# Reworked filler scheduling in the main attention loop: scores and exponentials split, per-group output tokens, and a new picker for projection and output units

A Trainium2 kernel in raw Bass for eight cores, reviewed for correctness before it was run.

## The reference

~~~python
import numpy as np
import jax
import jax.numpy as jnp
def _softmax(x, axis=-1):
    return jax.nn.softmax(x, axis=axis)
def _gelu(x):
    return jax.nn.gelu(x, approximate=True)
def _silu(x):
    return jax.nn.silu(x)
def _sigmoid(x):
    return jax.nn.sigmoid(x)
def _layernorm(x, axis=-1, eps=1e-5):
    m = jnp.mean(x, axis=axis, keepdims=True)
    v = jnp.var(x, axis=axis, keepdims=True)
    return (x - m) / jnp.sqrt(v + eps)
def _scatter_add(tgt, idx, src, axis=0):
    return tgt.at[idx].add(src)
def _segment_sum(src, seg, n):
    return jax.ops.segment_sum(src, seg, n)
kernel_name = 'mk_prb_d1_jaxref_1024_7d342d'
def setup_inputs(seed: int = 0):
    np.random.seed(seed)
    _w = jnp.asarray
    def _L0_attn_setup():
        import jax, jax.numpy as jnp
        import numpy as np
        _PAIRS = [(0, 1), (0, 2), (0, 3), (1, 2), (1, 3), (2, 3)]
        _J6 = jnp.array([[0, 0, 0, 0, 0, 1], [0, 0, 0, 0, -1, 0], [0, 0, 0, 1, 0, 0], [0, 0, 1, 0, 0, 0], [0, -1, 0, 0, 0, 0], [1, 0, 0, 0, 0, 0]], dtype=jnp.float32)
        _SCALE = 6.0 ** (-0.5)
        def exterior(p1, p2):
            parts = [p1[..., i] * p2[..., j] - p1[..., j] * p2[..., i] for i, j in _PAIRS]
            L = jnp.stack(parts, axis=-1)
            n = jnp.maximum(jnp.linalg.norm(L, axis=-1, keepdims=True), 1e-12)
            return L / n
        key = jax.random.key(seed)
        ks = jax.random.split(key, 9)
        B, T, D, H = (2, 2048, 1024, 16)
        s = D ** (-0.5)
        return {'x': jax.random.normal(ks[0], (B, T, D), dtype=jnp.float32), 'W1_q': jax.random.normal(ks[1], (4 * H, D), dtype=jnp.float32) * s, 'W2_q': jax.random.normal(ks[2], (4 * H, D), dtype=jnp.float32) * s, 'W1_k': jax.random.normal(ks[3], (4 * H, D), dtype=jnp.float32) * s, 'W2_k': jax.random.normal(ks[4], (4 * H, D), dtype=jnp.float32) * s, 'W_v': jax.random.normal(ks[5], (D, D), dtype=jnp.float32) * s, 'b_v': jnp.zeros((D,), dtype=jnp.float32), 'W_out': jax.random.normal(ks[6], (D, D), dtype=jnp.float32) * s, 'b_out': jnp.zeros((D,), dtype=jnp.float32)}
    _L0_attn_in = _L0_attn_setup()
    def _L0_ffn_setup():
        import jax, jax.numpy as jnp
        import numpy as np
        OUT_FEATURES = 512
        IN_FEATURES = 512
        def _unfold_tt(G1, G2):
            W = jnp.einsum('abcd,cefg->abefdg', G1, G2)
            return W.reshape(OUT_FEATURES, IN_FEATURES)
        key = jax.random.key(seed)
        ks = jax.random.split(key, 5)
        std = np.sqrt(2.0 / IN_FEATURES).astype(np.float32)
        x = jax.random.normal(ks[0], (8, 4096, 2 * IN_FEATURES), dtype=jnp.float32)
        G1_R = jax.random.uniform(ks[1], (1, 32, 4, 32), jnp.float32, -std, std)
        G2_R = jax.random.uniform(ks[2], (4, 16, 1, 16), jnp.float32, -std, std)
        G1_I = jax.random.uniform(ks[3], (1, 32, 4, 32), jnp.float32, -std, std)
        G2_I = jax.random.uniform(ks[4], (4, 16, 1, 16), jnp.float32, -std, std)
        bias_real = jnp.zeros((OUT_FEATURES,), jnp.float32)
        bias_imag = jnp.zeros((OUT_FEATURES,), jnp.float32)
        return {'x': x, 'G1_R': G1_R, 'G2_R': G2_R, 'G1_I': G1_I, 'G2_I': G2_I, 'bias_real': bias_real, 'bias_imag': bias_imag}
    _L0_ffn_in = _L0_ffn_setup()
    _d = {
        "L0_attn_x": _L0_attn_in["x"],
        "L0_attn_W1_q": _L0_attn_in["W1_q"],
        "L0_attn_W2_q": _L0_attn_in["W2_q"],
        "L0_attn_W1_k": _L0_attn_in["W1_k"],
        "L0_attn_W2_k": _L0_attn_in["W2_k"],
        "L0_attn_W_v": _L0_attn_in["W_v"],
        "L0_attn_b_v": _L0_attn_in["b_v"],
        "L0_attn_W_out": _L0_attn_in["W_out"],
        "L0_attn_b_out": _L0_attn_in["b_out"],
        "L0_ffn_G1_R": _L0_ffn_in["G1_R"],
        "L0_ffn_G2_R": _L0_ffn_in["G2_R"],
        "L0_ffn_G1_I": _L0_ffn_in["G1_I"],
        "L0_ffn_G2_I": _L0_ffn_in["G2_I"],
        "L0_ffn_bias_real": _L0_ffn_in["bias_real"],
        "L0_ffn_bias_imag": _L0_ffn_in["bias_imag"],
    }
    _x0 = _d["L0_attn_x"]
    _d["L0_attn_x"] = jax.random.normal(jax.random.fold_in(jax.random.key(seed), 1), (32, 2048, 1024), dtype=_x0.dtype)
    del _x0
    return _d
def reference(L0_attn_x, L0_attn_W1_q, L0_attn_W2_q, L0_attn_W1_k, L0_attn_W2_k, L0_attn_W_v, L0_attn_b_v, L0_attn_W_out, L0_attn_b_out, L0_ffn_G1_R, L0_ffn_G2_R, L0_ffn_G1_I, L0_ffn_G2_I, L0_ffn_bias_real, L0_ffn_bias_imag):
    def _L0_attn_ref(x, W1_q, W2_q, W1_k, W2_k, W_v, b_v, W_out, b_out):
        import jax, jax.numpy as jnp
        import numpy as np
        _PAIRS = [(0, 1), (0, 2), (0, 3), (1, 2), (1, 3), (2, 3)]
        _J6 = jnp.array([[0, 0, 0, 0, 0, 1], [0, 0, 0, 0, -1, 0], [0, 0, 0, 1, 0, 0], [0, 0, 1, 0, 0, 0], [0, -1, 0, 0, 0, 0], [1, 0, 0, 0, 0, 0]], dtype=jnp.float32)
        _SCALE = 6.0 ** (-0.5)
        def exterior(p1, p2):
            parts = [p1[..., i] * p2[..., j] - p1[..., j] * p2[..., i] for i, j in _PAIRS]
            L = jnp.stack(parts, axis=-1)
            n = jnp.maximum(jnp.linalg.norm(L, axis=-1, keepdims=True), 1e-12)
            return L / n
        B, T, D = x.shape
        H = W1_q.shape[0] // 4
        d_head = D // H
        q1 = (x @ W1_q.T).reshape(B, T, H, 4)
        q2 = (x @ W2_q.T).reshape(B, T, H, 4)
        L_q = exterior(q1, q2)
        k1 = (x @ W1_k.T).reshape(B, T, H, 4)
        k2 = (x @ W2_k.T).reshape(B, T, H, 4)
        L_k = exterior(k1, k2)
        JL_k = L_k @ _J6.T
        scores = jnp.einsum('bqhc,bkhc->bhqk', L_q, JL_k) * _SCALE
        causal = jnp.tril(jnp.ones((T, T), dtype=bool))
        scores = jnp.where(causal, scores, -jnp.inf)
        attn = jax.nn.softmax(scores, axis=-1)
        v = (x @ W_v.T + b_v).reshape(B, T, H, d_head)
        out = jnp.einsum('bhqk,bkhd->bqhd', attn, v).reshape(B, T, D)
        return out @ W_out.T + b_out
    def _L0_ffn_ref(x, G1_R, G2_R, G1_I, G2_I, bias_real, bias_imag):
        import jax, jax.numpy as jnp
        import numpy as np
        OUT_FEATURES = 512
        IN_FEATURES = 512
        def _unfold_tt(G1, G2):
            W = jnp.einsum('abcd,cefg->abefdg', G1, G2)
            return W.reshape(OUT_FEATURES, IN_FEATURES)
        W_real = _unfold_tt(G1_R, G2_R)
        W_imag = _unfold_tt(G1_I, G2_I)
        x_real, x_imag = jnp.split(x, 2, axis=-1)
        out_real = x_real @ W_real.T - x_imag @ W_imag.T + bias_real
        out_imag = x_real @ W_imag.T + x_imag @ W_real.T + bias_imag
        return jnp.concatenate([out_real, out_imag], axis=-1)
    x = L0_attn_x
    xn = _layernorm(x, axis=-1)
    x = x + _L0_attn_ref(xn, L0_attn_W1_q, L0_attn_W2_q, L0_attn_W1_k, L0_attn_W2_k, L0_attn_W_v, L0_attn_b_v, L0_attn_W_out, L0_attn_b_out) + _L0_ffn_ref(xn, L0_ffn_G1_R, L0_ffn_G2_R, L0_ffn_G1_I, L0_ffn_G2_I, L0_ffn_bias_real, L0_ffn_bias_imag)
    return x
~~~

## The kernel before

This version passed the check below.

~~~python
import numpy as np
from collections import deque
from contextlib import ExitStack
import concourse.bass as bass
import concourse.mybir as mybir
from concourse.bass import AP
from concourse.bass_utils import run_bass_kernel_spmd
F32 = mybir.dt.float32
BF16 = mybir.dt.bfloat16
AF = mybir.ActivationFunctionType
OP = mybir.AluOpType
AX = mybir.AxisListType
NB = 4
T = 2048
D = 1024
H = 16
CH = 4
NCH = 4
RING = 20
SCALE = 6.0 ** (-0.5)
LN2 = 0.6931471805599453
COMP = [3, 2, 0, 1]
class Sem:
    def __init__(self, stack, nc, name):
        self.h = stack.enter_context(nc.semaphore(name))
        self.n = 0
        self.had = {}
    def inc(self, instr, k=1):
        instr.then_inc(self.h, k)
        self.n += k
        return self.n
    def wait(self, eng, n):
        if n > self.had.get(id(eng), 0):
            eng.wait_ge(self.h, n)
            self.had[id(eng)] = n
def view(t, off, dims, p0=0, np_=128):
    a = t[:]
    row = a.ap[0][0]
    return AP(a.tensor, a.offset + p0 * row + off, [[row, np_]] + [list(d) for d in dims])
def dview(a, off, dims):
    return AP(a.tensor, a.offset + off, [list(d) for d in dims])
def build(nb=NB):
    nc = bass.Bass("TRN2", target_bir_lowering=False, dynamic_dma_scratch_size=4096)
    def din(name, shape):
        return nc.dram_tensor(name, list(shape), F32, kind="ExternalInput").ap()
    x_d = din("x", [nb * T, D])
    wqk_d = din("wqkT", [D, 256])
    wv_d = din("wvT", [D, D])
    wo_d = din("woP", [D, D])
    bv_d = din("bvP", [128, 8])
    bout_d = din("bout", [D])
    bri_d = din("bri", [D])
    g1_d = din("g1x", [2, 32, 128])
    g2_d = din("g2x", [2, 16, 64])
    tri_d = din("c_tri", [128, 256])
    y_d = nc.dram_tensor("y", [nb * T, D], F32, kind="ExternalOutput").ap()
    st = ExitStack()
    def sb(name, cols, dtype):
        return st.enter_context(nc.sbuf_tensor(name, [128, cols], dtype))
    with st:
        wqk = sb("wqk", 8 * 256, BF16)
        wv = sb("wv", 8 * 1024, BF16)
        wo = sb("wo", 8 * 1024, BF16)
        wr = sb("wr", 4 * 512, BF16)
        wi = sb("wi", 4 * 512, BF16)
        wn = sb("wn", 4 * 512, BF16)
        xnT = [sb(f"xnT{i}", CH * 1024, BF16) for i in range(4)]
        vt = sb("vt", RING * 1024, BF16)
        fk = sb("fk", RING * 512, BF16)
        fq = [sb(f"fq{i}", 4 * 512, BF16) for i in range(2)]
        oT = [sb(f"oT{i}", 8 * 512, BF16) for i in range(2)]
        ex = [sb(f"ex{i}", 4 * 512, BF16) for i in range(3)]
        xst = [sb(f"xst{i}", D, F32) for i in range(3)]
        xb = [sb(f"xb{i}", D, F32) for i in range(2)]
        xnb = [sb(f"xnb{i}", D, BF16) for i in range(2)]
        fpad = sb("fpad", 2 * 1024, BF16)
        qks = sb("qks", 8 * 96, F32)
        ua = sb("ua", 4 * 96, F32)
        ub = sb("ub", 4 * 96, F32)
        n2 = sb("n2", 64, F32)
        rn = sb("rn", 64, F32)
        stat = [sb(f"stat{i}", 16, F32) for i in range(2)]
        rden = sb("rden", 512, F32)
        outb = sb("outb", D, F32)
        tri = sb("tri", 256, BF16)
        ones = sb("ones", 32, BF16)
        cvec = sb("cvec", 2, F32)
        bvs = sb("bvs", 8, F32)
        bvh = sb("bvh", 16, BF16)
        def ps(name, cols):
            return st.enter_context(nc.psum_tensor(name, [128, cols], F32))
        S = ps("S", 2048)
        OA = ps("OA", 512)
        OB = ps("OB", 512)
        DN = ps("DN", 512)
        F = ps("F", 512)
        def sem(name):
            return Sem(st, nc, "sem_" + name)
        tS, vS, sS, gS = sem("t"), sem("v"), sem("s"), sem("g")
        d_wqk, d_wo, d_c = sem("wqk"), sem("wo"), sem("c")
        d_wv = [sem(f"wv{i}") for i in range(2)]
        d_tri, d_g2, d_b = sem("tri"), sem("g2"), sem("b")
        d_x = [sem(f"x{i}") for i in range(3)]
        d_xt = [sem(f"xt{i}") for i in range(2)]
        d_f = sem("f")
        d_xb = [sem(f"xb{i}") for i in range(2)]
        d_y = [sem(f"y{i}") for i in range(2)]
        TE, VE, SE, GE, SY = nc.tensor, nc.vector, nc.scalar, nc.gpsimd, nc.sync
        NT = nb * T // 128
        NC = NT // CH
        f_free = [0]
        x_used = [0, 0, 0]
        xt_in = {}
        xnb_free = [None, None]
        xt_used = {}
        f_in = {}
        fpad_free = [None]
        v_in = {}
        o_in = {}
        o_used = {}
        q_used = [0, 0]
        kv_used = {}
        s_free = [0, 0]
        ex_free = [0, 0, 0]
        acc_free = [0, 0]
        xb_in = [0, 0]
        outb_in = [0]
        ffn_in = [0]
        def wait_for(eng, token):
            if token is not None:
                token[0].wait(eng, token[1])
        ident = tri[:, 128:256]
        d_tri.inc(GE.dma_start(tri[:], tri_d), 16)
        d_wqk.inc(GE.dma_start(view(wqk, 0, [[256, 8], [1, 256]]),
                               dview(wqk_d, 0, [[256, 128], [128 * 256, 8], [1, 256]])), 16)
        for half in range(2):
            for q in range(2):
                d_wv[half].inc(GE.dma_start(view(wv, q * 4096 + half * 512, [[1024, 4], [1, 512]]),
                                            dview(wv_d, q * 512 * 1024 + half * 512,
                                                  [[1024, 128], [128 * 1024, 4], [1, 512]])), 16)
        for q in range(4):
            d_wo.inc(GE.dma_start(view(wo, q * 2048, [[1024, 2], [1, 1024]]),
                                  dview(wo_d, q * 256 * 1024, [[1024, 128], [128 * 1024, 2], [1, 1024]])), 16)
        for i in range(3):
            d_x[i].inc(SY.dma_start(xst[i][:], x_d[i * 128:(i + 1) * 128, :]), 16)
        fb = vt[:].bitcast(F32)
        G1O, G2O, TERM = 8 * 512, 8 * 512 + 1024, 8 * 512 + 1536
        def fview(off, dims):
            return dview(fb, off, [list(fb.ap[0])] + dims)
        for ri in range(2):
            for j in range(4):
                d_g2.inc(SY.dma_start(fview(G1O + (ri * 4 + j) * 128, [[1, 128]]),
                                      dview(g1_d[ri], j * 8 * 128, [[128, 8], [0, 16], [1, 128]])), 16)
            d_g2.inc(SY.dma_start(fview(G2O + ri * 64, [[1, 64]]),
                                  dview(g2_d[ri], 0, [[0, 8], [64, 16], [1, 64]])), 16)
        d_c.inc(SY.dma_start(bvs[:], bv_d), 16)
        vS.inc(VE.memset(cvec[:, 0:1], 1e-5))
        vS.inc(VE.memset(cvec[:, 1:2], 20 * LN2))
        vS.inc(VE.memset(ones[:], 1.0))
        vS.inc(VE.memset(fpad[:], 0.0))
        consts = vS.n
        def load_x(t):
            s = t % 3
            if t >= 3:
                vS.wait(SY, x_used[s])
                d_x[s].inc(SY.dma_start(xst[s][:], x_d[t * 128:(t + 1) * 128, :]), 16)
        def ln_stats(t):
            s, q = t % 3, stat[t % 2]
            d_x[s].wait(VE, 16 * (t // 3 + 1))
            vS.inc(VE.bn_stats(q[:, 0:6], xst[s][:, 0:512]))
            vS.inc(VE.bn_stats(q[:, 6:12], xst[s][:, 512:1024]))
            vS.wait(VE, vS.n)
            return vS.inc(VE.bn_aggr(q[:, 12:14], q[:, 0:12]))
        def ln_rstd(t, stats):
            q = stat[t % 2]
            vS.wait(SE, max(stats, consts))
            sS.inc(SE.activation(q[:, 14:15], q[:, 13:14], AF.Ln, bias=cvec[:, 0:1]))
            sS.wait(SE, sS.n)
            return sS.inc(SE.activation(q[:, 15:16], q[:, 14:15], AF.Exp, scale=-0.5))
        def ln_apply(t, rstd, on_pe=False):
            s, q, u = t % 3, stat[t % 2], t % 2
            c = t // CH
            sS.wait(VE, rstd)
            wait_for(VE, xnb_free[u])
            x_used[s] = vS.inc(VE.tensor_scalar(xnb[u][:], xst[s][:], q[:, 12:13], q[:, 15:16],
                                                OP.subtract, OP.mult))
            if on_pe:
                transpose_x(t)
                return
            vS.wait(SY, x_used[s])
            if c >= 4:
                tS.wait(SY, xt_used[c - 4])
            dst = view(xnT[c % 4], (t % CH) * 1024, [[128, 8], [1, 128]])
            xt_in[t] = xnb_free[u] = (d_xt[u], d_xt[u].inc(SY.dma_start_transpose(dst, xnb[u][:]), 16))
        def transpose_pe(p, blocks):
            sS.wait(TE, s_free[p])
            d_tri.wait(TE, 16)
            for k, blk in enumerate(blocks):
                ins = TE.matmul(S[:, p * 1024 + k * 128:p * 1024 + (k + 1) * 128], blk, ident,
                                start=True, stop=True)
            return tS.inc(ins)
        def transpose_x(t):
            p, u = t % 2, t % 2
            vS.wait(TE, x_used[t % 3])
            mm = transpose_pe(p, [xnb[u][:, k * 128:(k + 1) * 128] for k in range(8)])
            xnb_free[u] = (tS, mm)
            tS.wait(SE, mm)
            o = (t % CH) * 1024
            s_free[p] = sS.inc(SE.activation(xnT[t // CH][:, o:o + 1024], S[:, p * 1024:(p + 1) * 1024],
                                             AF.Copy))
            xt_in[t] = (sS, sS.n)
        def transpose_features(t0):
            for j in range(2):
                t, p = t0 + j, j
                mm = transpose_pe(p, [fpad[:, j * 1024 + k * 128:j * 1024 + (k + 1) * 128] for k in range(8)])
                tS.wait(SE, mm)
                sS.inc(SE.activation(view(fq[0], t * 128, [[512, 4], [1, 128]]),
                                     view(S, p * 1024, [[128, 4], [1, 128]]), AF.Copy))
                s_free[p] = sS.inc(SE.activation(fk[:, t * 512:t * 512 + 512],
                                                 S[:, p * 1024 + 512:(p + 1) * 1024], AF.Copy))
            fpad_free[0] = (tS, mm)
            f_in[t0 // 2] = (sS, sS.n)
        def xnT_of(t, kc):
            o = (t % CH) * 1024 + kc * 128
            return xnT[(t // CH) % 4][:, o:o + 128]
        def evicted(n):
            f_free[0] = n
            background()
        def by_columns(lo, hi, stationary, moving, start, stop):
            for j in range(4):
                ins = TE.matmul(F[32 * j:32 * j + 32, lo:hi], stationary[:, 32 * j:32 * j + 32], moving,
                                start=start, stop=stop, tile_position=(0, 32 * j))
            return ins
        def qk_unit(c, p, on_pe=False):
            t0 = c * CH + 2 * p
            d_wqk.wait(TE, 16)
            vS.wait(TE, f_free[0])
            for j in range(2):
                wait_for(TE, xt_in[t0 + j])
                for kc in range(8):
                    ins = by_columns(j * 256, (j + 1) * 256, xnT_of(t0 + j, kc),
                                     wqk[:, kc * 256:(kc + 1) * 256], start=(kc == 0), stop=(kc == 7))
                    if (j, kc) == (1, 7):
                        tS.inc(ins)
                    yield 0.5
            while ext:
                ext.popleft()()
            tS.wait(VE, tS.n)
            vS.inc(VE.tensor_copy(view(qks, 0, [[96, 8], [1, 64]]), view(F, 0, [[64, 8], [1, 64]])))
            n = vS.inc(VE.tensor_copy(view(qks, 64, [[96, 8], [1, 32]]), view(F, 16, [[64, 8], [1, 32]])))
            ext.extend(exterior_pieces(t0, on_pe))
            evicted(n)
        def exterior_pieces(t0, on_pe=False):
            def plane(v, slot, n):
                return view(qks, v * 96 + slot * 16, [[192, 4], [1, n * 16]])
            def plane3(v, slot):
                return view(qks, v * 96 + slot * 16, [[192, 4], [16, 3], [1, 16]])
            def one3(v):
                return view(qks, v * 96, [[192, 4], [0, 3], [1, 16]])
            def first(t, half):
                return view(t, half * 48, [[96, 4], [1, 48]])
            def first3(t, half):
                return view(t, half * 48, [[96, 4], [16, 3], [1, 16]])
            def products():
                vS.wait(VE, f_tok)
                vS.inc(VE.tensor_tensor(first(ua, 0), plane(0, 2, 3), plane(1, 3, 3), OP.mult))
                vS.inc(VE.tensor_tensor(first(ub, 0), plane(0, 3, 3), plane(1, 2, 3), OP.mult))
                vS.inc(VE.tensor_tensor(first3(ua, 1), plane3(0, 1), one3(1), OP.mult))
                vS.inc(VE.tensor_tensor(first3(ub, 1), one3(0), plane3(1, 1), OP.mult))
            def squares():
                vS.wait(VE, vS.n)
                vS.inc(VE.tensor_tensor(ua[:], ua[:], ub[:], OP.subtract))
                vS.wait(VE, vS.n)
                vS.inc(VE.tensor_tensor(ub[:], ua[:], ua[:], OP.mult))
            got = []
            def norms():
                vS.wait(VE, vS.n)
                vS.inc(VE.tensor_reduce(view(n2, 0, [[16, 4], [1, 16]]),
                                        view(ub, 0, [[96, 4], [1, 16], [16, 6]]), AX.X, OP.add))
                vS.wait(VE, vS.n)
                vS.inc(VE.tensor_scalar(n2[:], n2[:], 1e-24, None, OP.max))
                got.append(vS.n)
            def rsqrt():
                vS.wait(SE, max(got[0], consts))
                sS.inc(SE.activation(rn[:], n2[:], AF.Ln, scale=2.0 ** 40))
                sS.wait(SE, sS.n)
                got.append(sS.inc(SE.activation(rn[:], rn[:], AF.Exp, scale=-0.5, bias=cvec[:, 1:2])))
            def scale():
                sS.wait(VE, got[1])
                wait_for(VE, fpad_free[0])
                def heads(off, n):
                    return (view(fpad, off, [[1024, 2], [32, 16], [1, n]]))
                def comps(off, n):
                    return view(ua, off, [[192, 2], [1, 16], [16, n]])
                def rnb(side, n):
                    return view(rn, side * 16, [[32, 2], [1, 16], [0, n]])
                vS.inc(VE.tensor_tensor(heads(0, 6), comps(0, 6), rnb(0, 6), OP.mult))
                vS.inc(VE.tensor_tensor(heads(512, 3), comps(96 + 48, 3), rnb(1, 3), OP.mult))
                vS.inc(VE.tensor_tensor(heads(515, 3), comps(96, 3), rnb(1, 3), OP.mult))
                c = t0 // CH
                if on_pe:
                    vS.wait(TE, vS.n)
                    transpose_features(t0)
                    return
                vS.wait(SY, vS.n)
                tS.wait(SY, q_used[c % 2])
                b = t0 // 16
                if b >= 1:
                    tS.wait(SY, kv_used[b - 1] if t0 % 16 >= CH else kv_used.get(b - 2, 0))
                for j in range(2):
                    t = t0 + j
                    d_f.inc(SY.dma_start_transpose(
                        view(fq[c % 2], (t % CH) * 128, [[512, 4], [1, 128]]),
                        fpad[:, j * 1024:j * 1024 + 512]), 16)
                    d_f.inc(SY.dma_start_transpose(
                        view(fk, (t % RING) * 512, [[128, 4], [1, 128]]),
                        fpad[:, j * 1024 + 512:j * 1024 + 1024]), 16)
                f_in[t0 // 2] = fpad_free[0] = (d_f, d_f.n)
            f_tok = vS.n
            def on_dve(piece):
                def run():
                    piece()
                    return True
                return run
            return [on_dve(products), on_dve(squares), on_dve(norms), rsqrt, on_dve(scale)]
        def v_unit(t, half):
            wait_for(TE, xt_in[t])
            d_wv[half].wait(TE, 32)
            vS.wait(TE, f_free[0])
            for kc in range(8):
                ins = by_columns(0, 512, xnT_of(t, kc),
                                 wv[:, kc * 1024 + half * 512:kc * 1024 + half * 512 + 512],
                                 start=(kc == 0), stop=(kc == 7))
                if kc == 7:
                    tS.inc(ins)
                yield 1.0
            tS.wait(VE, tS.n)
            b = t // 16
            if b >= 1:
                tS.wait(VE, kv_used[b - 1] if t % 16 >= CH else kv_used.get(b - 2, 0))
            if t == 2 * CH:
                gS.wait(VE, ffn_in[0])
            o = (t % RING) * 1024 + half * 512
            v_in[t, half] = vS.inc(VE.tensor_copy(vt[:, o:o + 512], F[:]))
            evicted(v_in[t, half])
        def load_xb(t):
            s = t % 2
            d_y[s].wait(SY, 16 * (t // 2))
            if t < 2:
                vS.wait(SY, outb_in[0])
            d_xb[s].inc(SY.dma_start(xb[s][:], x_d[t * 128:(t + 1) * 128, :]), 16)
            d_xb[s].wait(GE, d_xb[s].n)
            vS.wait(GE, outb_in[0])
            for h in range(2):
                gS.inc(GE.tensor_tensor(xb[s][:, h * 512:(h + 1) * 512], xb[s][:, h * 512:(h + 1) * 512],
                                        outb[:, h * 512:(h + 1) * 512], OP.add))
            xb_in[s] = gS.n
        def out_unit(t, half):
            c, s = t // CH, t % 2
            gS.wait(TE, ffn_in[0])
            vS.wait(TE, f_free[0])
            for kc in range(8):
                w = (wr, wi)[half] if kc < 4 else (wn, wr)[half]
                by_columns(0, 512, xnT_of(t, kc), w[:, (kc % 4) * 512:(kc % 4) * 512 + 512],
                           start=(kc == 0), stop=False)
                yield 1.0
            vS.wait(TE, o_in[c])
            d_wo.wait(TE, 64)
            for gs in range(8):
                o = gs * 512 + (t % CH) * 128
                ins = by_columns(0, 512, oT[c % 2][:, o:o + 128],
                                 wo[:, gs * 1024 + half * 512:gs * 1024 + half * 512 + 512],
                                 start=False, stop=(gs == 7))
                if gs == 7:
                    tS.inc(ins)
                yield 1.0
            tS.wait(VE, tS.n)
            xt_used[c] = o_used[c] = tS.n
            gS.wait(VE, xb_in[s])
            cols = slice(half * 512, half * 512 + 512)
            n = vS.inc(VE.tensor_tensor(xb[s][:, cols], F[:], xb[s][:, cols], OP.add))
            if half == 1:
                vS.wait(SY, vS.n)
                d_y[s].inc(SY.dma_start(y_d[t * 128:(t + 1) * 128, :], xb[s][:]), 16)
                if t + 2 < NT:
                    later.append(lambda: load_xb(t + 2))
            evicted(n)
        def ffn_weights():
            d_g2.wait(GE, d_g2.n)
            for ri in range(2):
                for j in range(4):
                    for c in range(4):
                        a = fview(G1O + (ri * 4 + j) * 128 + c * 32, [[1, 32], [0, 16]])
                        b = fview(G2O + ri * 64 + c * 16, [[0, 32], [1, 16]])
                        if c > 0:
                            gS.inc(GE.tensor_tensor(fview(TERM + 512, [[16, 32], [1, 16]]), a, b, OP.mult))
                            gS.wait(GE, gS.n)
                            dst = fview(TERM, [[1, 512]]) if c < 3 else (wr, wi)[ri][:, j * 512:(j + 1) * 512]
                            gS.inc(GE.tensor_tensor(dst, fview(TERM, [[1, 512]]), fview(TERM + 512, [[1, 512]]),
                                                    OP.add))
                        else:
                            gS.inc(GE.tensor_tensor(fview(TERM, [[16, 32], [1, 16]]), a, b, OP.mult))
                        gS.wait(GE, gS.n)
            ffn_in[0] = gS.inc(GE.tensor_scalar(wn[:], wi[:], -1.0, None, OP.mult))
        def bias_unit():
            d_c.wait(VE, 16)
            vS.inc(VE.tensor_copy(bvh[:, 0:8], bvs[:]))
            vS.wait(VE, vS.n)
            vS.inc(VE.tensor_tensor(bvh[:, 8:16], bvs[:], bvh[:, 0:8], OP.subtract))
            vS.wait(VE, vS.n)
            vS.inc(VE.tensor_copy(view(vt, 18 * 1024, [[128, 16], [1, 128]]), view(bvh, 0, [[1, 16], [0, 128]])))
            tok = vS.n
            for s, src in enumerate((bout_d, bri_d)):
                d_b.inc(SY.dma_start(xb[s][:], dview(src, 0, [[0, 128], [1, 1024]])), 16)
            d_wo.wait(TE, 64)
            vS.wait(TE, tok)
            for half in range(2):
                vS.wait(TE, f_free[0])
                for k in range(16):
                    ins = TE.matmul(F[:], vt[:, 18 * 1024 + k * 128:18 * 1024 + k * 128 + 128],
                                    wo[:, (k % 8) * 1024 + half * 512:(k % 8) * 1024 + half * 512 + 512],
                                    start=(k == 0), stop=(k == 15))
                    if k == 15:
                        tS.inc(ins)
                    yield 1.0
                cols = slice(half * 512, half * 512 + 512)
                d_b.wait(VE, 32)
                vS.inc(VE.tensor_tensor(outb[:, cols], xb[0][:, cols], xb[1][:, cols], OP.add))
                tS.wait(VE, tS.n)
                vS.wait(VE, vS.n)
                evicted(vS.inc(VE.tensor_tensor(outb[:, cols], F[:], outb[:, cols], OP.add)))
            outb_in[0] = vS.n
            load_xb(0)
            load_xb(1)
        def shape(c, kt):
            return max(kt - 4 * (c % NCH), 0) * 128
        def in_pairs(c, kt):
            return c % NCH >= 2 and shape(c, kt) < 256
        def scores(i, c, g, kt, m0, heads):
            b, w = c // NCH, c % NCH
            t = 16 * b + kt
            off = shape(c, kt)
            pairs = range(m0 // 2, (m0 + heads) // 2)
            sS.wait(TE, max(s_free[p] for p in pairs))
            wait_for(TE, f_in[max(t // 2, (16 * b + 4 * w + 3) // 2)])
            for m in range(m0, m0 + heads):
                o = (t % RING) * 512 + g * 128
                ins = TE.matmul(S[:, m * 512 + off:(m + 1) * 512],
                                fk[32 * m:32 * m + 6, o:o + 128],
                                fq[c % 2][32 * m:32 * m + 6, g * 512 + off:(g + 1) * 512],
                                start=True, stop=True, tile_position=(32 * m, 0))
            q_used[c % 2] = tS.inc(ins)
            tS.wait(SE, tS.n)
            tS.wait(SE, ex_free[i % 3])
            dims = [[512, heads], [1, 512 - off]]
            n = sS.inc(SE.activation(view(ex[i % 3], m0 * 512 + off, dims), view(S, m0 * 512 + off, dims),
                                     AF.Exp, scale=SCALE))
            for p in pairs:
                s_free[p] = n
        def mask(i, c, g, kt, tok):
            sS.wait(VE, tok[1])
            d_tri.wait(VE, 16)
            blk = view(ex[i % 3], shape(c, kt), [[512, 4], [1, 128]])
            return (vS, vS.inc(VE.tensor_tensor(blk, blk, view(tri, 0, [[0, 4], [1, 128]]), OP.mult)))
        def sums(i, c, g, kt, tok):
            b, w = c // NCH, c % NCH
            t = 16 * b + kt
            last = 4 * w + 3
            off = shape(c, kt)
            wait_for(TE, tok)
            vS.wait(TE, v_in[t, g // 2])
            if kt == 0:
                vS.wait(TE, acc_free[0])
                sS.wait(TE, acc_free[1])
            e = ex[i % 3]
            for part, acc in enumerate((OA, OB, DN)):
                for m in range(4):
                    o = (t % RING) * 1024 + (4 * g + m) * 64 + part * 32
                    ins = TE.matmul(acc[32 * m:32 * m + 32, off:512],
                                    ones[:, 0:32] if part == 2 else vt[:, o:o + 32],
                                    e[:, m * 512 + off:(m + 1) * 512],
                                    start=(kt == 0), stop=(kt == last), tile_position=(0, 32 * m))
            ex_free[i % 3] = tS.inc(ins)
            if kt == last and g == 3 and w == NCH - 1:
                kv_used[b] = tS.n
        def reciprocals():
            tS.wait(SE, tS.n)
            vS.wait(SE, acc_free[0])
            acc_free[1] = sS.inc(SE.activation(rden[:], DN[:], AF.Ln))
            sS.wait(SE, sS.n)
            return sS.inc(SE.activation(rden[:], rden[:], AF.Exp, scale=-1.0))
        def normalize(c, g, mm, r):
            tS.wait(VE, mm)
            sS.wait(VE, r)
            tS.wait(VE, o_used.get(c - 2, 0))
            for part, acc in enumerate((OA, OB)):
                o = (2 * g + part) * 512
                vS.inc(VE.tensor_tensor(oT[c % 2][:, o:o + 512], acc[:], rden[:], OP.mult))
            acc_free[0] = vS.n
            if g == 3:
                o_in[c] = vS.n
        ext = deque()
        lns = deque()
        later = deque()
        pieces_at_once = [1]
        def background():
            for _ in range(pieces_at_once[0]):
                for lane in [lane for lane in (ext, lns) if lane]:
                    if lane.popleft()():
                        break
        def ln_pipeline(tiles, on_pe=False):
            stats, rstd = {}, {}
            tiles = list(tiles)
            def first(t):
                def piece():
                    stats[t] = ln_stats(t)
                    return True
                return piece
            def second(t, follower):
                def piece():
                    rstd[t] = ln_rstd(t, stats[t])
                    if follower is not None:
                        stats[follower] = ln_stats(follower)
                    return follower is not None
                return piece
            def third(t):
                def piece():
                    ln_apply(t, rstd[t], on_pe)
                    if t + 3 < NT:
                        if on_pe:
                            load_x(t + 3)
                        else:
                            later.append(lambda: load_x(t + 3))
                    return True
                return piece
            out = [first(tiles[0])]
            for t, follower in zip(tiles, tiles[1:] + [None]):
                out += [second(t, follower), third(t)]
            return out
        vS.wait(TE, consts)
        ffn_weights()
        for piece in ln_pipeline(range(CH), True):
            piece()
        for p in range(2):
            for _ in qk_unit(0, p, True):
                pass
            while ext:
                ext.popleft()()
        lns.extend(ln_pipeline(range(CH, 2 * CH), True))
        for half in range(2):
            for t in range(CH):
                for _ in v_unit(t, half):
                    pass
        while lns:
            lns.popleft()()
        def chunk_units(c):
            nxt, prev = c + 1, c - 1
            qk = [qk_unit(nxt, p) for p in range(2)] if nxt < NC else []
            vs = deque(v_unit(nxt * CH + t, h) for t in range(CH) for h in range(2)) if nxt < NC else deque()
            outs = deque(out_unit(prev * CH + t, h) for t in range(CH) for h in range(2)) if c else deque()
            cost = 8.0 * len(qk) + 8.0 * len(vs) + 16.0 * len(outs) + (32.0 if c == 0 else 0.0)
            units = deque()
            if c == 0:
                units.extend([qk[0], *[vs.popleft() for _ in range(4)], qk[1], *vs, bias_unit()])
            elif not qk:
                units.extend(outs)
            else:
                units.extend([qk[0], vs.popleft(), vs.popleft()])
                while outs:
                    units.append(outs.popleft())
                    if vs:
                        units.append(vs.popleft())
                    if len(outs) == 6:
                        units.append(qk[1])
            return units, cost
        pend = deque()
        ends = deque()
        i = 0
        def pull(units, state, target):
            while units and state[0] < target:
                try:
                    state[0] += next(units[0])
                except StopIteration:
                    units.popleft()
                    return
        def finish_sums(p):
            sums(*p)
            _, c, g, kt, _ = p
            if kt == 4 * (c % NCH) + 3:
                mm = tS.n
                ends.append((c, g, mm, reciprocals()))
        def quotas(c, steps, cost):
            def of(kt):
                return (512 - shape(c, kt)) / 512
            act = [of(kt) * 1.72 + (0.34 if in_pairs(c, kt) else 0.87) + (1.2 if kt == 1 else 0.0)
                   for _, kt in steps]
            pe = [5 * of(kt) + 2.0 if in_pairs(c, kt) else 4 * of(kt) + 1.5 for _, kt in steps]
            least = [12.0 if kt == 1 else 0.0 for _, kt in steps]
            low, high = 0.0, 100.0
            for _ in range(60):
                r = (low + high) / 2
                q = [max(x, r * a - p) for a, p, x in zip(act, pe, least)]
                low, high = (r, high) if sum(q) < cost else (low, r)
            return q
        for c in range(NC):
            w = c % NCH
            units, cost = chunk_units(c)
            pieces_at_once[0] = 2 if c == 0 else 1
            if c + 2 < NC:
                lns.extend(ln_pipeline(range((c + 2) * CH, (c + 3) * CH)))
            steps = [(g, kt) for g in range(4) for kt in range(4 * w + 4)]
            quota = quotas(c, steps, cost)
            state, target = [0.0], 0.0
            for k, (g, kt) in enumerate(steps):
                pairs = in_pairs(c, kt)
                scores(i, c, g, kt, 0, 2 if pairs else 4)
                if quota[k] > 9.0 and k >= 2:
                    pull(units, state, target + 0.45 * quota[k])
                if len(pend) == 2:
                    finish_sums(pend.popleft())
                if pairs:
                    scores(i, c, g, kt, 2, 2)
                if pend and pend[-1][3] >= 4 * (pend[-1][1] % NCH):
                    p = pend.pop()
                    pend.append(p[:4] + (mask(*p),))
                pend.append((i, c, g, kt, (sS, sS.n)))
                target += quota[k]
                if ends and c < NC - 1:
                    pull(units, state, target - 0.3 * quota[k])
                while ends:
                    normalize(*ends.popleft())
                pull(units, state, target)
                if later and k % 2 == 1:
                    later.popleft()()
                i += 1
            while units:
                pull(units, state, 1e9)
            for lane in (ext, lns):
                while lane:
                    lane.popleft()()
            while later:
                later.popleft()()
        p = pend.pop()
        pend.append(p[:4] + (mask(*p),))
        while pend:
            finish_sums(pend.popleft())
        while ends:
            normalize(*ends.popleft())
        for t in range(CH):
            for half in range(2):
                for _ in out_unit((NC - 1) * CH + t, half):
                    pass
            while later:
                later.popleft()()
        for s in range(2):
            d_y[s].wait(SY, d_y[s].n)
    return nc
def kernel(L0_attn_x, L0_attn_W1_q, L0_attn_W2_q, L0_attn_W1_k, L0_attn_W2_k,
           L0_attn_W_v, L0_attn_b_v, L0_attn_W_out, L0_attn_b_out,
           L0_ffn_G1_R, L0_ffn_G2_R, L0_ffn_G1_I, L0_ffn_G2_I,
           L0_ffn_bias_real, L0_ffn_bias_imag):
    def f32(a):
        return np.asarray(a, dtype=np.float32)
    x = np.ascontiguousarray(f32(L0_attn_x))
    sides = [(f32(L0_attn_W1_q), f32(L0_attn_W2_q)), (f32(L0_attn_W1_k), f32(L0_attn_W2_k))]
    cols = [m.reshape(H, 4, D)[:, i, :] for side in sides for m in side for i in COMP]
    wqkT = np.ascontiguousarray(np.concatenate(cols, axis=0).T)
    wvT = np.ascontiguousarray(f32(L0_attn_W_v).T)
    feat = np.array([(4 * g + m) * 64 + s * 32 + d
                     for g in range(4) for s in range(2) for m in range(4) for d in range(32)])
    woP = np.ascontiguousarray(f32(L0_attn_W_out).T[feat])
    bvP = np.ascontiguousarray(f32(L0_attn_b_v)[feat].reshape(8, 128).T)
    bout = np.ascontiguousarray(f32(L0_attn_b_out))
    bri = np.concatenate([f32(L0_ffn_bias_real), f32(L0_ffn_bias_imag)])
    g1x = np.stack([np.ascontiguousarray(f32(a)[0].transpose(2, 1, 0).reshape(32, 128))
                    for a in (L0_ffn_G1_R, L0_ffn_G1_I)])
    g2x = np.stack([np.ascontiguousarray(f32(a)[:, :, 0, :].transpose(2, 0, 1).reshape(16, 64))
                    for a in (L0_ffn_G2_R, L0_ffn_G2_I)])
    c_tri = np.concatenate([(np.arange(128)[None, :] >= np.arange(128)[:, None]).astype(np.float32),
                            np.eye(128, dtype=np.float32)], axis=1)
    shared = dict(wqkT=wqkT, wvT=wvT, woP=woP, bvP=bvP, bout=bout, bri=bri, g1x=g1x, g2x=g2x, c_tri=c_tri)
    nc = build(NB)
    in_maps = []
    for core in range(8):
        m = dict(shared)
        m["x"] = np.ascontiguousarray(x[core * NB:(core + 1) * NB].reshape(NB * T, D))
        in_maps.append(m)
    res = run_bass_kernel_spmd(nc, in_maps, core_ids=list(range(8)))
    return np.concatenate([np.asarray(r["y"], dtype=np.float32).reshape(NB, T, D) for r in res.results], axis=0)
~~~

## The change

The change keeps the tensor engine busy while a head group's softmax sums are closed out. Scores and exponentials become separate calls, so the reciprocals can sit between the two exponential halves at a group end. The output projection waits per head group instead of per chunk. A `Fillers` object replaces the fixed unit list: it picks QK, V or output work by remaining cost, finishes units that are nearly done, and reserves output units for the group ends, where at least 12 units of filler work follow the normalization.

~~~diff
--- before.py
+++ after.py
@@ -363,11 +363,11 @@
                 w = (wr, wi)[half] if kc < 4 else (wn, wr)[half]
                 by_columns(0, 512, xnT_of(t, kc), w[:, (kc % 4) * 512:(kc % 4) * 512 + 512],
                            start=(kc == 0), stop=False)
                 yield 1.0
-            vS.wait(TE, o_in[c])
             d_wo.wait(TE, 64)
             for gs in range(8):
+                vS.wait(TE, o_in[c, gs // 2])
                 o = gs * 512 + (t % CH) * 128
                 ins = by_columns(0, 512, oT[c % 2][:, o:o + 128],
                                  wo[:, gs * 1024 + half * 512:gs * 1024 + half * 512 + 512],
                                  start=False, stop=(gs == 7))
@@ -435,9 +435,9 @@
         def shape(c, kt):
             return max(kt - 4 * (c % NCH), 0) * 128
         def in_pairs(c, kt):
             return c % NCH >= 2 and shape(c, kt) < 256
-        def scores(i, c, g, kt, m0, heads):
+        def scores(c, g, kt, m0, heads):
             b, w = c // NCH, c % NCH
             t = 16 * b + kt
             off = shape(c, kt)
             pairs = range(m0 // 2, (m0 + heads) // 2)
@@ -449,14 +449,16 @@
                                 fk[32 * m:32 * m + 6, o:o + 128],
                                 fq[c % 2][32 * m:32 * m + 6, g * 512 + off:(g + 1) * 512],
                                 start=True, stop=True, tile_position=(32 * m, 0))
             q_used[c % 2] = tS.inc(ins)
-            tS.wait(SE, tS.n)
+        def exps(i, c, kt, mm, m0, heads):
+            off = shape(c, kt)
+            tS.wait(SE, mm)
             tS.wait(SE, ex_free[i % 3])
             dims = [[512, heads], [1, 512 - off]]
             n = sS.inc(SE.activation(view(ex[i % 3], m0 * 512 + off, dims), view(S, m0 * 512 + off, dims),
                                      AF.Exp, scale=SCALE))
-            for p in pairs:
+            for p in range(m0 // 2, (m0 + heads) // 2):
                 s_free[p] = n
         def mask(i, c, g, kt, tok):
             sS.wait(VE, tok[1])
             d_tri.wait(VE, 16)
@@ -495,11 +497,9 @@
             tS.wait(VE, o_used.get(c - 2, 0))
             for part, acc in enumerate((OA, OB)):
                 o = (2 * g + part) * 512
                 vS.inc(VE.tensor_tensor(oT[c % 2][:, o:o + 512], acc[:], rden[:], OP.mult))
-            acc_free[0] = vS.n
-            if g == 3:
-                o_in[c] = vS.n
+            acc_free[0] = o_in[c, g] = vS.n
         ext = deque()
         lns = deque()
         later = deque()
         pieces_at_once = [1]
@@ -552,101 +552,136 @@
                 for _ in v_unit(t, half):
                     pass
         while lns:
             lns.popleft()()
-        def chunk_units(c):
-            nxt, prev = c + 1, c - 1
-            qk = [qk_unit(nxt, p) for p in range(2)] if nxt < NC else []
-            vs = deque(v_unit(nxt * CH + t, h) for t in range(CH) for h in range(2)) if nxt < NC else deque()
-            outs = deque(out_unit(prev * CH + t, h) for t in range(CH) for h in range(2)) if c else deque()
-            cost = 8.0 * len(qk) + 8.0 * len(vs) + 16.0 * len(outs) + (32.0 if c == 0 else 0.0)
-            units = deque()
-            if c == 0:
-                units.extend([qk[0], *[vs.popleft() for _ in range(4)], qk[1], *vs, bias_unit()])
-            elif not qk:
-                units.extend(outs)
-            else:
-                units.extend([qk[0], vs.popleft(), vs.popleft()])
-                while outs:
-                    units.append(outs.popleft())
-                    if vs:
-                        units.append(vs.popleft())
-                    if len(outs) == 6:
-                        units.append(qk[1])
-            return units, cost
-        pend = deque()
-        ends = deque()
-        i = 0
-        def pull(units, state, target):
-            while units and state[0] < target:
-                try:
-                    state[0] += next(units[0])
-                except StopIteration:
-                    units.popleft()
-                    return
-        def finish_sums(p):
-            sums(*p)
-            _, c, g, kt, _ = p
-            if kt == 4 * (c % NCH) + 3:
-                mm = tS.n
-                ends.append((c, g, mm, reciprocals()))
+        class Unit:
+            def __init__(self, gen, cost):
+                self.gen, self.left = gen, cost
+            def run(self, n):
+                while n > 0 and self.left > 0:
+                    done = next(self.gen)
+                    self.left -= done
+                    n -= done
+                if self.left <= 0:
+                    for _ in self.gen:
+                        raise AssertionError("cost")
+        class Fillers:
+            def __init__(self, c):
+                nxt, prev = c + 1, c - 1
+                self.qk, self.vs, self.outs = deque(), deque(), deque()
+                if nxt < NC:
+                    self.qk.extend(Unit(qk_unit(nxt, p), 8.0) for p in range(2))
+                    self.vs.extend(Unit(v_unit(nxt * CH + t, h), 8.0) for t in range(CH) for h in range(2))
+                if c == 0:
+                    self.vs.append(Unit(bias_unit(), 32.0))
+                else:
+                    self.outs.extend(Unit(out_unit(prev * CH + t, h), 16.0)
+                                     for t in range(CH) for h in range(2))
+                self.now = None
+                self.done = 0.0
+                self.started = 0
+                self.ends = 4
+                self.cost = sum(u.left for q in (self.qk, self.vs, self.outs) for u in q)
+            def choose(self, end):
+                n = self.started
+                self.started += 1
+                if self.qk and not end and n != 1 and (n == 0 or n >= 5):
+                    return self.qk.popleft()
+                spare = len(self.outs) - self.ends
+                if self.outs and (end or not self.vs or 16 * spare > 8 * len(self.vs)):
+                    return self.outs.popleft()
+                for q in (self.vs, self.qk, self.outs):
+                    if q:
+                        return q.popleft()
+                return None
+            def work(self, target, end=False, slack=3.0):
+                while self.done < target - 0.4:
+                    if self.now is None:
+                        self.now = self.choose(end)
+                        if self.now is None:
+                            return
+                    u = self.now
+                    n = target - self.done
+                    n = u.left if u.left <= n + slack else n
+                    left = u.left
+                    u.run(n)
+                    self.done += left - u.left
+                    if u.left > 0:
+                        return
+                    self.now = None
+                    if target - self.done < 8.0 and not end:
+                        return
+            def rest(self):
+                self.work(1e9, True)
         def quotas(c, steps, cost):
             def of(kt):
                 return (512 - shape(c, kt)) / 512
             act = [of(kt) * 1.72 + (0.34 if in_pairs(c, kt) else 0.87) + (1.2 if kt == 1 else 0.0)
                    for _, kt in steps]
-            pe = [5 * of(kt) + 2.0 if in_pairs(c, kt) else 4 * of(kt) + 1.5 for _, kt in steps]
+            pe = [5 * of(kt) + 2.0 if in_pairs(c, kt) else 4 * of(kt) + 1.0 for _, kt in steps]
             least = [12.0 if kt == 1 else 0.0 for _, kt in steps]
             low, high = 0.0, 100.0
             for _ in range(60):
                 r = (low + high) / 2
                 q = [max(x, r * a - p) for a, p, x in zip(act, pe, least)]
                 low, high = (r, high) if sum(q) < cost else (low, r)
             return q
+        def last_of_group(p):
+            return p[3] == 4 * (p[1] % NCH) + 3
+        pend = deque()
+        i = 0
         for c in range(NC):
             w = c % NCH
-            units, cost = chunk_units(c)
+            fill = Fillers(c)
             pieces_at_once[0] = 2 if c == 0 else 1
             if c + 2 < NC:
                 lns.extend(ln_pipeline(range((c + 2) * CH, (c + 3) * CH)))
             steps = [(g, kt) for g in range(4) for kt in range(4 * w + 4)]
-            quota = quotas(c, steps, cost)
-            state, target = [0.0], 0.0
+            quota = quotas(c, steps, fill.cost)
+            target = 0.0
             for k, (g, kt) in enumerate(steps):
                 pairs = in_pairs(c, kt)
-                scores(i, c, g, kt, 0, 2 if pairs else 4)
-                if quota[k] > 9.0 and k >= 2:
-                    pull(units, state, target + 0.45 * quota[k])
-                if len(pend) == 2:
-                    finish_sums(pend.popleft())
+                due = pend.popleft() if len(pend) == 2 else None
+                end = due is not None and last_of_group(due)
+                scores(c, g, kt, 0, 2 if pairs else 4)
+                mm = tS.n
+                exps(i, c, kt, mm, 0, 2 if pairs or end else 4)
+                if due is not None:
+                    sums(*due)
+                if end:
+                    ended, r = tS.n, reciprocals()
                 if pairs:
-                    scores(i, c, g, kt, 2, 2)
+                    scores(c, g, kt, 2, 2)
+                    mm = tS.n
+                if pairs or end:
+                    exps(i, c, kt, mm, 2, 2)
                 if pend and pend[-1][3] >= 4 * (pend[-1][1] % NCH):
                     p = pend.pop()
                     pend.append(p[:4] + (mask(*p),))
                 pend.append((i, c, g, kt, (sS, sS.n)))
                 target += quota[k]
-                if ends and c < NC - 1:
-                    pull(units, state, target - 0.3 * quota[k])
-                while ends:
-                    normalize(*ends.popleft())
-                pull(units, state, target)
+                if end:
+                    normalize(due[1], due[2], ended, r)
+                    fill.ends -= 1
+                    fill.work(max(target, fill.done + 12.0), True)
+                else:
+                    fill.work(target, False, 8.0 if kt == 0 else 3.0)
                 if later and k % 2 == 1:
                     later.popleft()()
                 i += 1
-            while units:
-                pull(units, state, 1e9)
+            fill.rest()
             for lane in (ext, lns):
                 while lane:
                     lane.popleft()()
             while later:
                 later.popleft()()
         p = pend.pop()
         pend.append(p[:4] + (mask(*p),))
         while pend:
-            finish_sums(pend.popleft())
-        while ends:
-            normalize(*ends.popleft())
+            p = pend.popleft()
+            sums(*p)
+            if last_of_group(p):
+                normalize(p[1], p[2], tS.n, reciprocals())
         for t in range(CH):
             for half in range(2):
                 for _ in out_unit((NC - 1) * CH + t, half):
                     pass
~~~

## The check

The check is the build for the chip, then a run in the instruction-level simulator with its race detector on. The run must end, and the outputs must be finite and agree with the reference within bounds. The ways it can end:

A. it passes
B. a data race: two accesses to the same memory (SBUF, PSUM or DRAM) that nothing orders, a PSUM bank conflict among them
C. a semaphore race: a wait that different increments can meet, or an increment or clear that is not ordered with a wait and can change what the wait sees
D. deadlock or hang: instructions wait on each other for ever, whether the build finds the cycle, the simulator stops, or the run times out
E. NaN or inf turns up in an output or on the way
F. wrong values: finite, but they differ from the reference by more than the check allows
G. a read of memory that was never written or still holds another tile's data, or an access out of bounds
H. the build refuses the kernel: no space, an operand or instruction that the hardware rules do not allow, or a check of the builder such as low-precision accumulation
I. the chip stops the program with an error

## The review, before the run

Most waits use a count already emitted (`Sem.n` or a saved token), and such waits cannot form a cycle. The exceptions deserve the attention. `ln_stats` waits on an absolute count, `d_x[s].wait(VE, 16 * (t // 3 + 1))`, while the matching `load_x` may still sit in `later`, popped only once per odd `k`.

**Checked and safe**
- `o_in[c, gs // 2]`: `normalize` writes slices `2*g+part`, so `gs // 2` is the right group. For c > 0 the previous chunk's group 3 is normalized at k=1 before `fill.work`. At k=0 only the QK unit runs, or two FFN matmul steps in the last chunk, so no KeyError.
- `kv_used[b-1]` is set by `sums` at k=1. In chunk 4 the k=0 target is 14.0, so only the 8-cost QK unit runs.
- S banks: `exps` updates `s_free` per pair, and the next `scores` waits on the maximum. `ex_free[i % 3]` comes from step i-3, whose sums were emitted at step i-1.
- OA/OB/DN/rden: the next group's kt=0 sums come one step after `normalize` and wait on both `acc_free` values. `reciprocals` waits for the old `rden` readers.
- Unit costs match the yields: 8, 8, 16, 32. F has one user at a time through `self.now`.
- `xb`: in a w=0 chunk (c=4), `load_xb` for its third tile is popped at k=3 and used at k=9; the fourth tile's is popped at k=7 and used at k=13. Longer chunks have more slack.
- Masks and the final drain keep their old order.

**Least trusted place: chunk 0, layer-norm lane against `later`**

In chunk 0 `pieces_at_once` is 2 and `lns` holds nine pieces for tiles 8–11. The prelude loaded x tiles up to 10; `load_x(11)` is queued by the third piece of tile 8.

Cost is 112, so each group's quotas are about 6.98, 12, 5.00 and 4.01.

- k=0: QK unit evicts; products and squares run.
- k=1: V0 evicts; norms, then rsqrt plus `first(8)`.
- k=2: V1 evicts; scale, then `second(8)`.
- k=3: V2 runs half way. `later` is empty.
- k=4: V2 evicts; `third(8)` queues `load_x(11)`, then `second(9)`. Even k, so no pop.
- k=5: a group end. Target is 46.98 and `done` is 32. With `end=True` the picker skips QK and does not return after one unit.
  - V3 evicts: `third(9)`, then `second(10)`, which emits `ln_stats(11)`. VE now waits for `d_x[2] >= 64`; loads 2, 5 and 8 supply only 48.
  - V4 follows, since 8 <= 6.98 + 3. Its eviction runs `third(10)`: VE's `tensor_scalar` for tile 10 lands behind that wait, and SY gets `vS.wait(SY, x_used[s])` plus the transpose DMA.
  - Only then does `later.popleft()()` put `load_x(11)` on SY.

SY waits for VE's tile-10 apply. VE is stopped before `bn_stats` of tile 11, waiting for the load that stands behind SY's wait. Each engine executes its own stream in order, synchronized only by semaphores (the Trainium skill, "Trainium Architecture — The Big Picture"). Neither side can move.

The old code also emitted `ln_stats(11)` before its load. However, at k=5 it evicted only V3 and then ran part of the second QK unit, so `load_x(11)` reached SY before `third(10)`. The new picker evicts two V units in one step and loses that margin.

Chunks with w=0 or w=1 after the first run one piece per eviction. Traced, they pop `load_x` in time (c=4: queued and popped at k=9, needed at k=12). Chunk 0 hangs first anyway.

Numerics, shapes and dtypes are unchanged. No new race shows up in the steps before the hang.

Chances: A 6, B 3, C 1, D 86, E 0.5, F 1.5, G 0.5, H 1, I 0.5.

Forecast: D

## The result

The version deadlocked.

~~~text
DeadlockException: Deadlock detected!
simulate(): machine quiescent with 5 timeline(s) still parked — deadlock:
  core 0 I-1272: parked on SemWait { wait: SyncWait { sync_type: semaphore, id: 114, ant_name: Some("sem_x2"), wait_mode: sem_ge_imm, wait_value: Some(64), wait_reg: None }, receive_overhead_ns: 11 }
  core 0 I-1315: parked on SemWait { wait: SyncWait { sync_type: semaphore, id: 101, ant_name: Some("sem_v"), wait_mode: sem_ge_imm, wait_value: Some(110), wait_reg: None }, receive_overhead_ns: 0 }
  core 0 I-1317: parked on SemWait { wait: SyncWait { sync_type: semaphore, id: 101, ant_name: Some("sem_v"), wait_mode: sem_ge_imm, wait_value: Some(108), wait_reg: None }, receive_overhead_ns: 4 }
  core 0 I-1342: parked on SemWait { wait: SyncWait { sync_type: semaphore, id: 101, ant_name: Some("sem_v"), wait_mode: sem_ge_imm, wait_value: Some(109), wait_reg: None }, receive_overhead_ns: 12 }
  core 0 I-1816: parked on SemWait { wait: SyncWait { sync_type: semaphore, id: 118, ant_name: Some("sem_xb0"), wait_mode: sem_ge_imm, wait_value: Some(16), wait_reg: None }, receive_overhead_ns: 8 }
  Core 0: DVE waits for SP, SP waits for DVE.
  Core 0: DVE is stuck at I-1272 (EventSemaphore, just before kernel.py:170): sem_x2 (Sem114) is 48 and must be >= 64. SP I-1321 (DMACopy, kernel.py:166) would add 16, but comes 2 instructions after I-1315, where SP is stuck; 17 more instructions would add to it.
  Core 0: SP is stuck at I-1315 (EventSemaphore, just before kernel.py:194): sem_v (Sem101) is 105 and must be >= 110. DVE I-1273 (BNStats, kernel.py:170) would add 1, but comes 1 instruction after I-1272, where DVE is stuck; 1217 more instructions would add to it.
  Core 0: PE is stuck at I-1342 (EventSemaphore, just before kernel.py:231): sem_v (Sem101) is 105 and must be >= 109. DVE I-1273 (BNStats, kernel.py:170) would add 1, but comes 1 instruction after I-1272, where DVE is stuck; 1217 more instructions would add to it.
  Core 0: ACT is stuck at I-1317 (EventSemaphore, just before kernel.py:177): sem_v (Sem101) is 105 and must be >= 108. DVE I-1273 (BNStats, kernel.py:170) would add 1, but comes 1 instruction after I-1272, where DVE is stuck; 1217 more instructions would add to it.
  Core 0: PL is stuck at I-1816 (EventSemaphore, just before kernel.py:355): sem_xb0 (Sem118) is 0 and must be >= 16. SP I-1815 (DMACopy, kernel.py:351) would add 16, but comes 16 instructions after I-1315, where SP is stuck; 31 more instructions would add to it.
~~~

## The repair

A later version passed the same check. Against the failing version:

~~~diff
--- before.py
+++ after.py
@@ -527,10 +527,7 @@
                 def piece():
                     ln_apply(t, rstd[t], on_pe)
                     if t + 3 < NT:
-                        if on_pe:
-                            load_x(t + 3)
-                        else:
-                            later.append(lambda: load_x(t + 3))
+                        load_x(t + 3)
                     return True
                 return piece
             out = [first(tiles[0])]
@@ -665,7 +662,7 @@
                     fill.work(max(target, fill.done + 12.0), True)
                 else:
                     fill.work(target, False, 8.0 if kt == 0 else 3.0)
-                if later and k % 2 == 1:
+                if later and (k % 2 == 1 or w == 0):
                     later.popleft()()
                 i += 1
             fill.rest()
~~~

## Which parts matter

Each of these was run through the same check:

- only the part of the repair at lines 530 to 533 (from `if on_pe:`) of the failing version: passed the check
- only the part of the repair at lines 668 to 668 (from `if later and k % 2 == 1:`) of the failing version: passed the check

## Why

**The fault.** In the main loop `third(t)` does not load x tile `t + 3`; it queues the load:

`later.append(lambda: load_x(t + 3))`

The queue is popped once per odd step, after the filler work:

`if later and k % 2 == 1:`

`ln_stats(t + 3)` is emitted from the layer-norm lane, which advances as units evict. Its wait is an absolute count, `d_x[s].wait(VE, 16 * (t // 3 + 1))`, so it can be emitted before the load that satisfies it. The old schedule already did that for tile 11, but harmlessly. `Fillers.work` with `end=True` finishes two V units in one step, and that closes a cycle.

**Events in chunk 0.** The prelude loads tiles up to 10. Tiles 2, 5 and 8 give sem_x2 = 48. Tile 11 needs 16 * (11 // 3 + 1) = 64. Quotas are about 6.98, 12, 5.00 and 4.01.

- k=4: V2 evicts. `third(8)` queues `load_x(11)`; `second(9)` follows. k is even, so nothing is popped.
- k=5: step 3 falls due and ends a group. Target is about 46.98, `done` is 32.
  - V3 evicts: `third(9)`, then `second(10)`, which emits `ln_stats(11)`.
  - `done` is 40, and `end` suppresses the early return. V4 runs (8 <= 6.98 + 3) and evicts: `third(10)`, then `second(11)`.
  - Only now does the pop emit `load_x(11)`.

Code order on DVE: apply of tile 9, wait for tile 11's load, two `bn_stats`, `bn_aggr`, V4's copy, apply of tile 10. Code order on SP: wait for tile 10's apply, its transpose, `load_x(11)`. So DVE waits for a load that stands behind SP's wait, and SP waits for an apply that stands behind DVE's wait.

**The message fits by count.** DVE wants sem_x2 >= 64 and sees 48. With sem_v at 105, the blocked DVE instructions are 106 and 107 (`bn_stats`), 108 (`bn_aggr`), 109 (V4's copy) and 110 (tile 10's apply). SP is parked on 110, and the load comes two instructions later: the transpose, then I-1321. ACT wants 108 for `ln_rstd(11)`. PE wants 109, the `f_free` left by V4. The Pool engine wants an xb load further down SP's queue. These three are bystanders.

**The repair.** Each part passed alone, so either is enough and neither is needed beside the other.

- Lines 530–533 call `load_x(t + 3)` directly in `third(t)`. In the lane, `third(t)` always comes before the piece that emits `ln_stats(t + 3)`. On SP the load then stands behind the apply of tile `t` and earlier work, never behind the apply of tile `t + 2`. This cures the cause, whatever the filler schedule.
- Line 668 pops at every step when `w == 0`. `load_x(11)` is then emitted at the end of k=4, ahead of both k=5 evictions. This truly removes the cycle too, and is not a silenced check. But the order still rests on quotas and eviction counts, and chunks with `w != 0` keep the odd-step pop.

The per-group `o_in`, the `scores`/`exps` split and the early `reciprocals` are unchanged by either part, and have no place in the cycle.

**Not settled.** Whether line 668 alone would hold under other quotas or unit costs: not run. Whether any later chunk would also have hung under the odd-step pop with `w == 0`: not run separately, since the failing run stopped in chunk 0 and each part changes how x loads are issued there.

## On a chip

It would hang on the chip as well, because the cycle lies in the order of instructions on SP and DVE and not in their timing. This rests on the code and on the Trainium skill, "Trainium Architecture — The Big Picture", where each engine has its own instruction stream and meets the others only through semaphores; no chip run is shown.

## The review in hindsight

The review named the fault and its letter. The deciding step was to single out the waits that do not use an already emitted count: "`ln_stats` waits on an absolute count ... while the matching `load_x` may still sit in `later`". It then replayed chunk 0 eviction by eviction with two pieces each and the computed quotas. That put `ln_stats(11)`, then `third(10)`, then the pop inside k=5.

The tool confirms its numbers: 48 against 64, SP parked before tile 10's transpose, and the load behind it.

The comparison with the old code also holds by count. There, k=5 evicted V3 and left the second QK unit unfinished, with the running count at 47.5 of 48, so the load was emitted before `third(10)`.

One claim stays untested: that c=4 would pop `load_x` in time under the odd-step rule. In each repair run x loads no longer follow that rule when `w == 0`. The companion line on `xb` tiles with `w == 0` is supported, since the run of lines 530–533 alone kept the odd-step pop for them.

## What to carry to other kernels

When a scheduler of side work is rewritten, list every wait whose target is computed from an index instead of taken from an increment already emitted, and check that the increment comes first in code order. The order a deferred queue gives can rest on how much work falls between two pops; a change that finishes two units in one step can break it without touching the queue. Here, tying the load to the piece that frees its buffer makes its order against `ln_stats` independent of the filler schedule, while popping more often only restores the margin.
